# A change to a kernel

A Trainium2 kernel in raw Bass. Each change is traced through the code before it is run; then its result is given, and at the end why.

## The inputs

From the reference program:

~~~python
kernel_name = 'mk_gnn_resnorm_d4_gnn_r64_0cca1a'
~~~

The reference program's inputs, by name, type and shape:

~~~text
x: float32 [50000, 128]
src: int32 [25000]
dst: int32 [25000]
edge_type_9: int32 [25000]
edge_weight: float32 [25000]
L0_gnn_Wq: float32 [128, 128]
L0_gnn_bq: float32 [128]
L0_gnn_Wk: float32 [128, 128]
L0_gnn_bk: float32 [128]
L0_gnn_Wv: float32 [128, 128]
L0_gnn_bv: float32 [128]
L0_gnn_Ws: float32 [128, 128]
L0_gnn_bs: float32 [128]
L0_gnn_Wg: float32 [384, 1]
L0_gnn_bg: float32 [1]
L0_gnn_gamma: float32 [128]
L0_gnn_beta: float32 [128]
L0_gnn_alpha: float32 []
L1_gnn_pool_w: float32 [128, 128]
L1_gnn_pool_b: float32 [128]
L1_gnn_final_w: float32 [128, 256]
L1_gnn_final_b: float32 [128]
L2_gnn_W_msg: float32 [128, 128]
L2_gnn_b_msg: float32 [128]
L2_gnn_edge_embed: float32 [9, 128]
L2_gnn_W_ih: float32 [384, 128]
L2_gnn_W_hh: float32 [384, 128]
L2_gnn_b_ih: float32 [384]
L2_gnn_b_hh: float32 [384]
L3_gnn_W: float32 [2, 128, 128]
L3_gnn_att_src: float32 [2, 128]
L3_gnn_att_dst: float32 [2, 128]
L3_gnn_bias: float32 [2, 128]
L3_gnn_gamma: float32 [2, 128]
L3_gnn_beta: float32 [2, 128]
~~~

## The kernel

This version passes the check below. Parts that the changes do not touch are left out, as marked.

~~~python
from contextlib import ExitStack
import concourse.bass as bass
from concourse import mybir
F32 = mybir.dt.float32
BF16 = mybir.dt.bfloat16
I32 = mybir.dt.int32
ALU = mybir.AluOpType
# ... lines 8 to 14 stand in the diff
EPS = 1e-5
SLOPE = 0.2
class Step:
    def __init__(self, h, u):
        self.h, self.u = h, u
    def back(self, k):
        t = self.u - k
        return Step(self.h + t // U if t < 0 else self.h, t % U)
    @property
    def index(self):
        return self.h * U + self.u
    def exists(self, n):
        return not isinstance(self.h, int) or 0 <= self.index < n
class Signal:
    def __init__(self, sem, steps, before):
        self.sem, self.steps, self.before = sem, steps, before
    def at(self, step):
        return self.sem, step.h * U + (step.u + 1 + self.before)
    def end(self):
        return self.sem, self.before + self.steps
class DmaSignals:
    def __init__(self, sems, steps, dmas, before):
        self.sems, self.steps, self.unit, self.before = sems, steps, 16 * dmas, before
    def sem(self, step):
        return self.sems[step.u]
    def at(self, step):
# ... lines 41 to 46 stand in the diff
        body(Step(j // U, j % U))
    with eng.Fori(first, last) as h:
        for u in range(U):
            body(Step(h, u))
    for j in range(last * U, n + lag):
        body(Step(j // U, j % U))
def gnn_kernel(nc, x, src, dst, edge_type, edge_weight,
# ... lines 54 to 57 left out
    N, H = x.shape
    E = src.shape[0]
    HEADS = 4
    HEAD = H // HEADS
# ... lines 62 to 65 left out
    EG = -(-E // EB)
    EPAD = EG * EB
    TILES = EPAD // P
    W0 = H + 2
    G = 4
    NB = -(-N // (G * P))
    G2 = 2
    NB2 = -(-N // (G2 * P))
    assert H == P and TYPES <= P and N < NO_ROW
    ctx = ExitStack()
    with ctx:
        def sb(name, shape, dt=F32):
# ... lines 78 to 84 stand in the diff
            return nc.dram_tensor(name, shape, dt, kind="Internal").ap()
        dst_pad = dram("dst_pad", [EPAD + 2], I32)
        src_pad = dram("src_pad", [EPAD], I32)
        type_pad = dram("type_pad", [EPAD], I32)
        weight_pad = dram("weight_pad", [EPAD])
        edge_table = dram("edge_table", [P, EG * 4 * ET], I32)
        xa = dram("xa", [N, H])
        xb = dram("xb", [N, H])
        att_rows = dram("att_rows", [N, W0])
        msg_rows = dram("msg_rows", [N, H])
        psum = ctx.enter_context(nc.psum_tensor("psum", [P, 8, 512], F32))
        banks = [psum[:, i, :] for i in range(8)]
        row_banks = psum[:, 6:8, :].rearrange("p b (t f) -> p (b t) f", t=2)
        ident = sb("ident", [P, P])
# ... lines 99 to 102 left out
        one = sb("one", [P, P])
        ones_bf = sb("ones_bf", [P, P], BF16)
        neg_half = sb("neg_half", [P, 2, G])
# ... lines 106 to 125 left out
        zeros = sb("zeros", [80, 25 * W0])
        zeros_msg = sb("zeros_msg", [80, 25 * H])
        pad_vals = sb("pad_vals", [P, 512], I32)
        type_i = sb("type_i", [P, 1], I32)
        lists = sb("lists", [P, 3, 2, P], I32)
        lists_w = sb("lists_w", [P, 2, P])
        lists_f = sb("lists_f", [P, 4, 2, P])
        table_sb = sb("table_sb", [P, EG * 4 * ET], I32)
        etab = ring("etab", [P, 4 * ET], 4, I32)
# ... lines 135 to 141 stand in the diff
        fresh = ring("fresh", [P, EB], 2)
        e1 = ring("e1", [P, EB], 2)
        e2 = ring("e2", [P, EB], 2)
        top = ring("top", [P, EB + 1], 2)
        pair = ring("pair", [P, 2, EB], 2)
        expd = ring("expd", [P, 2, EB], 2)
        total = ring("total", [P, EB], 2)
# ... lines 149 to 160 stand in the diff
        mv = ring("mv", [P, 2, G, 2], 4)
        neg_mean = ring("neg_mean", [P, 2, G], 4)
        var_eps = ring("var_eps", [P, 2, G], 4)
        rstd = ring("rstd", [P, 2, G], 4)
        shift = ring("shift", [P, 2, G], 4)
# ... lines 166 to 176 left out
        s_settled = sem("settled")
        s_list_steps = sem("edge_list_steps")
        s_zero = sem("zeros_made")
        s_fill_att = sem("att_rows_filled")
        s_fill_msg = sem("msg_rows_filled")
# ... lines 182 to 207 left out
        def pass_signals(kind, turn):
# ... lines 209 to 221 left out
            for name, n in dmas.items():
                key = ("edge_" if kind[0] == "e" else "node_") + name
                if key not in sems:
                    sems[key], value[key] = [sem(f"{key}{u}") for u in range(U)], [0] * U
# ... lines 226 to 229 left out
        STORE = {"n0": 6, "n1": 5, "n2": 6, "n3": 7}
# ... lines 231 to 236 left out
        def node_rows(a, step, g, nb, width):
            if isinstance(step.h, int):
                base = min(step.index * g * P, N - g * P)
            else:
                base = step.index * (g * P)
            flat = a.rearrange("n f -> (n f)")
            return flat[bass.ds(base * width, g * P * width)].rearrange("(p k) -> p k", p=P)
        def settled(eng):
            eng.sem_inc(s_settled, 1)
        block = ctx.enter_context(nc.Block())
        @block.sync
        def _(sp):
            n_w = [0]
            def load(to, frm):
                sp.dma_start(to, frm).then_inc(s_weights, 16)
                n_w[0] += 1
            sp.dma_start(dst_pad[1:E + 1].rearrange("(a b) -> a b", a=8), dst.rearrange("(a b) -> a b", a=8)).then_inc(s_lists, 16)
            sp.dma_start(src_pad[0:E].rearrange("(a b) -> a b", a=8), src.rearrange("(a b) -> a b", a=8)).then_inc(s_lists, 16)
            sp.dma_start(type_pad[0:E].rearrange("(a b) -> a b", a=8), edge_type.rearrange("(a b) -> a b", a=8)).then_inc(s_lists, 16)
            sp.dma_start(weight_pad[0:E].rearrange("(a b) -> a b", a=8), edge_weight.rearrange("(a b) -> a b", a=8)).then_inc(s_lists, 16)
            sp.wait_ge(s_pads, 3)
            pad = EPAD - E
            sp.dma_start(dst_pad[0:1].unsqueeze(0), pad_vals[0:1, 0:1]).then_inc(s_lists, 16)
            sp.dma_start(dst_pad[E + 1:EPAD + 2].unsqueeze(0), pad_vals[0:1, 1:pad + 2]).then_inc(s_lists, 16)
            sp.dma_start(src_pad[E:EPAD].unsqueeze(0), pad_vals[0:1, 256:256 + pad]).then_inc(s_lists, 16)
            sp.dma_start(type_pad[E:EPAD].unsqueeze(0), pad_vals[0:1, 256:256 + pad]).then_inc(s_lists, 16)
            sp.dma_start(weight_pad[E:EPAD].unsqueeze(0), pad_vals[0:1, 256:256 + pad].bitcast(F32)).then_inc(s_lists, 16)
            sp.wait_ge(s_lists, 9 * 16)
            for k, (a, off) in enumerate([(src_pad, 0), (dst_pad, 1), (dst_pad, 2), (weight_pad, 0)]):
# ... lines 266 to 268 left out
                sp.dma_start(to[:, 0, :], lo).then_inc(s_rows_in, 16)
                sp.dma_start(to[0:TILES - P, 1, :], hi).then_inc(s_rows_in, 16)
# ... lines 271 to 302 left out
            sp.wait_ge(s_const, 1)
            load(rows[:, 2, 0:H], b_ih[2 * H:3 * H].unsqueeze(0))
            load(rows[:, 2, H:3 * H], b_ih[0:2 * H].unsqueeze(0))
            load(rows[:, 3, H:4 * H], b_hh.unsqueeze(0))
            assert n_w[0] == N_WEIGHTS, n_w
            sp.wait_ge(s_prep, PREP_TABLE)
            sp.dma_start(edge_table, table_sb[:, :]).then_inc(s_table, 16)
            sp.wait_ge(s_table, 16)
            def edge_loads(kind, turn):
                s = S[kind, turn]
                def body(step):
                    u = step.u
                    if step.back(4).exists(EG):
                        sp.wait_ge(*s["scattered"].at(step.back(4)))
                    settled(sp)
                    sp.dma_start(etab[u][:, :], edge_table[:, bass.ds(step.index * (4 * ET), 4 * ET)]
                                 ).then_inc(s["table"].sem(step), 16)
                    sp.dma_start(dstb[u][:, :], dst_pad[bass.ds(step.index * EB, EB + 1)].partition_broadcast(P)
                                 ).then_inc(s["table"].sem(step), 16)
                    if kind == "e2":
                        sp.dma_start(typeb[u][0:TYPES, :],
                                     type_pad[bass.ds(step.index * EB, EB)].partition_broadcast(TYPES)
                                     ).then_inc(s["table"].sem(step), 16)
                run_steps(sp, EG, 0, body)
            def node_moves(kind, turn):
                s = S[kind, turn]
# ... lines 329 to 347 stand in the diff
                            to = to.rearrange("p g f -> p (g f)")
                        sp.dma_start(to, node_rows(msgs, step, g, nb, w)).then_inc(s["loaded"].sem(step), 16)
                    late = step.back(3)
                    if out_sig == "out2" and late.exists(nb):
                        if late.back(4).exists(nb):
                            sp.wait_ge(*s["sum"].at(late.back(4)))
                            settled(sp)
                        sp.dma_start(x_res[late.u][:, :, :].rearrange("p g f -> p (g f)"),
                                     node_rows(xa, late, g, nb, H)).then_inc(s["res"].sem(late), 16)
                    done = step.back(STORE[kind])
                    if done.exists(nb):
                        sp.wait_ge(*s[out_sig].at(done))
                        if isinstance(done.h, int) and done.index == nb - 1:
                            sp.wait_ge(*s["stored"].at(done.back(1)))
                        settled(sp)
# ... lines 363 to 369 stand in the diff
                (edge_loads if kind[0] == "e" else node_moves)(kind, turn)
        @block.gpsimd
        def _(pool):
            gp = nc.gpsimd
            gp.memset(pad_vals[:, 0:1], -1).then_inc(s_pads, 1)
            gp.memset(pad_vals[:, 1:256], PAD_DST).then_inc(s_pads, 1)
            gp.memset(pad_vals[:, 256:512], 0).then_inc(s_pads, 1)
            gp.memset(zeros[:, :], 0.0).then_inc(s_zero, 1)
            pool.wait_ge(s_zero, 1)
            gp.memset(zeros[:, :].rearrange("p (r w) -> p r w", w=W0)[:, :, W0 - 1:W0], -BIG)
            gp.memset(zeros_msg[:, :], 0.0).then_inc(s_zero, 1)
            gp.memset(ident[:, :], 0.0).then_inc(s_ident, 1)
            pool.wait_ge(s_ident, 1)
            gp.affine_select(out=ident[:, :], in_=ident[:, :], compare_op=ALU.not_equal, fill=1.0, base=0,
                             pattern=[[-1, P]], channel_multiplier=1).then_inc(s_ident, 1)
            gp.iota(type_i[:, :], pattern=[[0, 1]], base=0, channel_multiplier=1).then_inc(s_ident, 1)
            gp.memset(neg_half[:, :, :], -0.5).then_inc(s_ident, 1)
            pool.wait_ge(s_ident, 4)
            def edge_moves(kind, turn):
                s = S[kind, turn]
                x_now = x_of[kind, turn]
                target = att_rows if kind in ("e0", "e3") else msg_rows
                w = W0 if kind in ("e0", "e3") else H
                if kind == "e1":
                    pool.wait_ge(s_fill_msg, 16 * 25)
# ... lines 395 to 398 left out
                def body(step):
                    u = step.u
                    if step.exists(EG):
                        pool.wait_ge(*s["table"].at(step))
                        if step.back(4).exists(EG):
                            pool.wait_ge(*s["turned_src"].at(step.back(4)))
                        settled(pool)
                        for k in range(ET):
                            gp.indirect_dma_start(
                                out=x_src[u][:, k, :], out_offset=None, in_=x_now,
                                in_offset=bass.IndirectOffsetOnAxis(ap=etab[u][:, k:k + 1], axis=0),
                            ).then_inc(s["src"].sem(step), 16)
                        if kind in ("e0", "e3"):
                            if step.back(4).exists(EG):
                                pool.wait_ge(*s["turned_dst"].at(step.back(4)))
                            settled(pool)
                            for k in range(ET):
                                gp.indirect_dma_start(
                                    out=x_dst[u][:, k, :], out_offset=None, in_=x_now,
                                    in_offset=bass.IndirectOffsetOnAxis(ap=etab[u][:, ET + k:ET + k + 1], axis=0),
                                ).then_inc(s["dst"].sem(step), 16)
                    done = step.back(2)
                    if done.exists(EG):
                        pool.wait_ge(*s["copied"].at(done))
                        if kind == "e0" and isinstance(done.h, int) and done.index == 0:
                            pool.wait_ge(s_fill_att, 16 * 25)
                        settled(pool)
                        for k in range(ET):
                            rows_k = (row_out[done.u][:, k, :] if w == W0 else
                                      row_out[done.u][:, :, :].rearrange("p t f -> p (t f)")[:, k * H:(k + 1) * H])
                            gp.indirect_dma_start(
                                out=target,
                                out_offset=bass.IndirectOffsetOnAxis(ap=etab[done.u][:, 2 * ET + k:2 * ET + k + 1], axis=0),
                                in_=rows_k, in_offset=None, bounds_check=N - 1, oob_is_err=False,
                            ).then_inc(s["scattered"].sem(done), 16)
                run_steps(pool, EG, 2, body)
            def powers(s, step, first, second, nb, g):
                u = step.u
                one = step.back(first).exists(nb)
                two = second is not None and step.back(second).exists(nb)
                k = 1 if second is None else 2
                if one:
                    pool.wait_ge(*s["mv"].at(step.back(first)))
                if two:
                    pool.wait_ge(*s["mv2"].at(step.back(second)))
                settled(pool)
                gp.tensor_scalar(neg_mean[u][:, 0:k, 0:g], mv[u][:, 0:k, 0:g, 0], -1.0, None, ALU.mult)
                gp.tensor_scalar(var_eps[u][:, 0:k, 0:g], mv[u][:, 0:k, 0:g, 1], EPS, None, ALU.add
                                 ).then_inc(s["moments"].sem, 1)
                pool.wait_ge(*s["moments"].at(step))
                gp.tensor_tensor(rstd[u][:, 0:k, 0:g], var_eps[u][:, 0:k, 0:g], neg_half[:, 0:k, 0:g], ALU.pow
                                 ).then_inc(s["rstd"].sem, 1)
                pool.wait_ge(*s["rstd"].at(step))
                gp.tensor_tensor(shift[u][:, 0:k, 0:g], neg_mean[u][:, 0:k, 0:g], rstd[u][:, 0:k, 0:g], ALU.mult
                                 ).then_inc(s["shift"].sem, 1)
            def along(i):
                return wide[:, i, :].unsqueeze(1).broadcast_to([P, G, P])
            def node_0(turn):
                s = S["n0", 0]
                def body(step):
                    two = step.back(2)
                    if two.exists(NB):
                        pool.wait_ge(*s["norm"].at(two))
                        gp.tensor_tensor(n2[two.u], n2[two.u], along(GAM0), ALU.mult).then_inc(s["scaled"].sem, 1)
# ... lines 463 to 469 stand in the diff
            def node_1(turn):
                s = S["n1", 0]
                run_steps(pool, NB, 0, lambda step: powers(s, step, 0, None, NB, G))
            def node_2(turn):
                s = S["n2", 0]
                def body(step):
                    one = step.back(1)
# ... lines 477 to 483 stand in the diff
            def node_3(turn):
                s = S["n3", turn]
                final = turn == L3 - 1
                def body(step):
                    u = step.u
                    if step.exists(NB):
                        if step.back(4).exists(NB):
                            pool.wait_ge(*s["norm"].at(step.back(4)))
                        pool.wait_ge(*s["loaded"].at(step))
                        gp.tensor_tensor(n1[u], x_in[u], along(BIAS3 + turn), ALU.add).then_inc(s["xb"].sem, 1)
                    powers(s, step, 2, 4 if final else None, NB, G)
                    three = step.back(3)
                    if three.exists(NB):
                        pool.wait_ge(*s["norm"].at(three))
                        gp.tensor_tensor(n2[three.u], n2[three.u], along(GAM3 + turn), ALU.mult
                                         ).then_inc(s["scaled"].sem, 1)
                run_steps(pool, NB, 4 if final else 3, body)
            nodes = {"n0": node_0, "n1": node_1, "n2": node_2, "n3": node_3}
# ... lines 502 to 507 left out
        def _(pe):
# ... lines 509 to 536 left out
            def edge(kind, turn):
                s = S[kind, turn]
                def body(step):
# ... lines 540 to 581 left out
                    if before.exists(EG):
# ... lines 583 to 594 left out
                        elif kind == "e3":
                            pe.wait_ge(*s["acc"].at(before))
                            for k in range(ET):
# ... lines 598 to 602 left out
                                last = te.matmul(banks[6 + k // 2][:, o + P + 1:o + P + 2],
                                                 top[b][0:1, k * P + 1:(k + 1) * P + 1], one[0:1, 0:1],
                                                 start=True, stop=True)
                        else:
                            pe.wait_ge(*s["acc"].at(before))
                            for k in range(ET):
# ... lines 609 to 612 left out
                                else:
                                    last = te.transpose(banks[6][:, cs], acc[b][:, cs], ident[:, :])
                        last.then_inc(s["rows"].sem, 1)
                    if step.exists(EG) and kind == "e0":
# ... lines 617 to 619 left out
                        te.matmul(banks[5][:, :], head_ones[:, :], e1[d][:, :], start=True, stop=True
                                  ).then_inc(s["logits"].sem, 1)
                run_steps(pe, EG, 1, body)
            def node(kind, turn):
                s = S[kind, turn]
# ... lines 625 to 631 stand in the diff
                        pe.wait_ge(*s["loaded"].at(step))
# ... lines 633 to 648 stand in the diff
                    if two.exists(nb):
                        pe.wait_ge(*s[{"n0": "gated", "n1": "sum", "n2": "npre", "n3": "own"}[kind]].at(two))
                    if kind == "n0":
                        te.matmul(banks[2 + d][:, :], ones_bf[:, :], split[:, 0, :], start=True, stop=True)
                        te.matmul(banks[2 + d][:, :].rearrange("p (g f) -> p g f", g=g), neg_ident[:, :],
                                  msg_in[u][:, :, 0:H], start=False, stop=True, skip_group_check=True)
# ... lines 655 to 659 left out
                    elif kind == "n1":
                        te.matmul(banks[2 + d][:, :], ones_bf[:, :], split[:, 1, :], start=True, stop=True)
                        te.matmul(banks[2 + d][:, :], ident[:, :],
# ... lines 663 to 667 left out
                    elif kind == "n2":
                        for k in range(g):
                            bank = banks[2 + 2 * d + k]
                            te.matmul(bank[:, :], ones_bf[:, :], split[:, 2, :], start=True, stop=True)
                            te.matmul(bank[:, H:4 * H], xT[d][:, k * P:(k + 1) * P],
                                      wT[:, HH:HH + 3, :].rearrange("p c o -> p (c o)"),
                                      start=False, stop=True, skip_group_check=True)
                            last = te.matmul(bank[:, 0:3 * H], xT[d][:, (g + k) * P:(g + k + 1) * P],
                                             wT[:, IH:IH + 3, :].rearrange("p c o -> p (c o)"),
                                             start=False, stop=True, skip_group_check=True)
                    else:
                        for k in range(g):
                            xk = xT[d][:, k * P:(k + 1) * P]
                            te.matmul(banks[4 + d][:, k:k + 1], xk, self_col[:, turn:turn + 1], start=True, stop=True)
# ... lines 682 to 706 stand in the diff
                            act.wait_ge(*s["h_projected" if kind == "e3" else "projected"].at(two))
                        sc.copy(srcT[d][:, :], banks[0][:, :]).then_inc(s["copied_src"].sem, 1)
                        if kind in ("e0", "e3"):
                            act.wait_ge(*s["turned_dst"].at(step))
                            sc.copy(dstT[d][:, :], banks[1][:, :]).then_inc(s["copied_dst"].sem, 1)
                        act.wait_ge(*s["projected"].at(step))
                        if kind == "e0":
                            if two.exists(EG):
                                act.wait_ge(*s["prod"].at(two))
                            sc.activation(e2[d][:, :], banks[2][:, :], ACT.Identity, bias=cols[:, BQ:BQ + 1]
                                          ).then_inc(s["q"].sem, 1)
                        elif kind == "e1":
                            if two.exists(EG):
                                act.wait_ge(*s["acc"].at(two))
                            sc.activation(e1[d][:, :], banks[2][:, :], ACT.Relu, bias=cols[:, BPOOL:BPOOL + 1]
                                          ).then_inc(s["act"].sem, 1)
                        elif kind == "e3":
                            if two.exists(EG):
                                act.wait_ge(*s["d1"].at(two))
                            sc.mul(e1[d][:, :], banks[5][:, :], SLOPE).then_inc(s["sloped"].sem, 1)
                    if before.exists(EG) and kind != "e0":
                        v = before.u
                        act.wait_ge(*s["rows"].at(before))
                        if before.back(4).exists(EG):
                            act.wait_ge(*s["scattered"].at(before.back(4)))
                        if kind == "e3":
                            last = sc.copy(row_out[v], row_banks[:, :, 0:W0])
                        else:
                            last = sc.copy(row_out[v][:, :, :].rearrange("p t f -> p (t f)")[:, 0:EB], banks[6][:, :])
                        last.then_inc(s["copied"].sem, 1)
                    if step.exists(EG) and kind in ("e0", "e3"):
                        act.wait_ge(*s["d1"].at(step))
                        act.wait_ge(*s["d0"].at(step))
                        if two.exists(EG):
                            act.wait_ge(*s["acc"].at(two))
                        sc.activation(expd[d][:, :, :], pair[d][:, :, :], ACT.Exp).then_inc(s["exp"].sem, 1)
                run_steps(act, EG, 1, body)
            def node(kind, turn):
                s = S[kind, turn]
                g, nb = (G2, NB2) if kind == "n2" else (G, NB)
# ... lines 747 to 754 left out
                def body(step):
                    d = step.u % 2
                    if step.exists(nb):
                        act.wait_ge(*s["turned"].at(step))
# ... lines 759 to 761 left out
                    now = step.back(1)
                    u, d = now.u, now.u % 2
                    if now.exists(nb):
                        if kind == "n0":
                            act.wait_ge(*s["z"].at(now))
                            sc.activation(small[u][:, 1, :], small[u][:, 0, :], ACT.Sigmoid, bias=scal[:, 2:3]
                                          ).then_inc(s["gate"].sem, 1)
                            act.wait_ge(*s["gate"].at(now))
# ... lines 770 to 773 left out
                        elif kind == "n2":
                            act.wait_ge(*s["product"].at(now))
                            if now.back(2).exists(nb):
                                act.wait_ge(*s["zd"].at(now.back(2)))
# ... lines 778 to 780 left out
                            act.wait_ge(*s["npre"].at(now))
                            sc.activation(n2[u][:, 0:g, :], n1[u][:, 0:g, :], ACT.Tanh).then_inc(s["n"].sem, 1)
                        elif kind == "n3":
                            act.wait_ge(*s["pair"].at(now))
                            sc.activation(small[u][:, 4:6, :], small[u][:, 2:4, :], ACT.Exp).then_inc(s["exp"].sem, 1)
                            act.wait_ge(*s["coef"].at(now))
                            if now.back(2).exists(nb):
                                act.wait_ge(*s["y2"].at(now.back(2)))
                            for k in range(g):
                                last = sc.activation(n3[d][:, k, :], banks[2 + d][:, k * P:(k + 1) * P], ACT.Copy,
                                                     scale=small[u][:, 14, k:k + 1])
                            last.then_inc(s["own"].sem, 1)
                    if kind in ("n0", "n3"):
                        lag = 2 if kind == "n0" else 3
                        mid = step.back(lag)
                        if mid.exists(nb):
                            v = n2[mid.u] if kind == "n0" else n1[mid.u]
                            if kind == "n3" and final and mid.back(4).exists(nb):
                                act.wait_ge(*s["out2"].at(mid.back(4)))
                            normalise(mid, step.back(1), v, n2[mid.u], 0, "norm")
                    if kind != "n3" or final:
                        end = step.back(LAG[kind])
                        if end.exists(nb):
                            if end.back(4).exists(nb):
                                act.wait_ge(*s["stored"].at(end.back(4)))
                            v = n1[end.u] if kind in ("n0", "n1") else n2[end.u]
                            computed = {"n0": 1, "n1": 2, "n2": 2, "n3": 1}[kind]
                            normalise(end, step.back(computed), v, y_out[end.u],
# ... lines 809 to 816 stand in the diff
            ve = nc.vector
            prep = [0]
            def step_done(ins, at=None):
                prep[0] += 1
# ... lines 821 to 835 left out
            for u in range(4):
                last = ve.memset(row_out[u][:, :, H:W0], -BIG)
# ... lines 838 to 893 left out
            def edge(kind, turn):
# ... lines 895 to 910 left out
                def body(step):
# ... lines 912 to 918 left out
                    first = not before.exists(EG)
# ... lines 920 to 957 left out
                    if kind == "e0":
# ... lines 959 to 961 left out
                        ve.scalar_tensor_tensor(e1[d][:, :], banks[3][:, :], cols[:, BK:BK + 1], e2[d][:, :],
                                                ALU.add, ALU.mult).then_inc(s["prod"].sem, 1)
# ... lines 964 to 987 left out
                    ve.tensor_tensor(pair[d][:, 1, :], logit, top[d][:, 1:], ALU.subtract).then_inc(s["d1"].sem, 1)
# ... lines 989 to 997 left out
                    if kind == "e0":
                        ve.scalar_tensor_tensor(e1[d][:, :], banks[4][:, :], cols[:, BV:BV + 1], expd[d][:, 1, :],
                                                ALU.add, ALU.mult).then_inc(s["wv"].sem, 1)
# ... lines 1001 to 1007 left out
                    ve.tensor_tensor_scan(acc[d][:, :], expd[d][:, 0, :], (e1 if kind == "e0" else e2)[d][:, :],
                                          0.0 if first else acc[o][:, EB - 1:EB], ALU.mult, ALU.add
                                          ).then_inc(s["acc"].sem, 1)
                run_steps(dve, EG, 1 if kind == "e0" else 0, body)
# ... lines 1012 to 1023 left out
            def node_0(turn):
                s = S["n0", 0]
                def body(step):
                    one, two, three = step.back(1), step.back(2), step.back(3)
                    if one.exists(NB):
                        dve.wait_ge(*s["gated"].at(one))
                        ve.tensor_tensor(n2[one.u], n1[one.u], msg_in[one.u][:, :, 0:H], ALU.add
                                         ).then_inc(s["mix"].sem, 1)
                        dve.wait_ge(*s["mix"].at(one))
                        layernorm_stats(s, one, step, n2[one.u], 0, G, s["stats"], s["mv"])
                    if three.exists(NB):
                        dve.wait_ge(*s["residual"].at(three))
                        ve.scalar_tensor_tensor(n1[three.u], n2[three.u], 0.0, n3[three.u % 2],
                                                ALU.max, ALU.add).then_inc(s["sum"].sem, 1)
                        dve.wait_ge(*s["sum"].at(three))
                        layernorm_stats(s, three, step, n1[three.u], 1, G, s["stats2"], s["mv2"])
                    if two.exists(NB):
                        dve.wait_ge(*s["scaled"].at(two))
                        ve.tensor_tensor(n2[two.u], n2[two.u], along(BET0), ALU.add).then_inc(s["shifted"].sem, 1)
                        dve.wait_ge(*s["shifted"].at(two))
                        ve.tensor_scalar(n3[two.u % 2], n2[two.u], 0.0, scal[:, 0:1], ALU.min, ALU.mult
                                         ).then_inc(s["act"].sem, 1)
                    if step.exists(NB):
                        dve.wait_ge(*s["loaded"].at(step))
                        dve.wait_ge(*s["product"].at(step))
                        ve.tensor_tensor(small[step.u][:, 0, :], banks[4 + step.u % 2][:, 0:G],
                                         msg_in[step.u][:, :, H], ALU.add).then_inc(s["z"].sem, 1)
                run_steps(dve, NB, 3, body)
            def node_1(turn):
                s = S["n1", 0]
                def body(step):
                    u, d = step.u, step.u % 2
                    dve.wait_ge(*s["product"].at(step))
# ... lines 1057 to 1063 stand in the diff
                run_steps(dve, NB, 0, body)
            def node_2(turn):
                s = S["n2", 0]
                g = G2
                def body(step):
                    u, d = step.u, step.u % 2
                    if step.exists(NB2):
                        gate_banks = psum[:, 2 + 2 * d:4 + 2 * d, :]
                        dve.wait_ge(*s["gates"].at(step))
                        ve.tensor_tensor(n1[u][:, 0:g, :], gates[d][:, :, 0, :], gate_banks[:, :, 3 * H:4 * H], ALU.mult
                                         ).then_inc(s["rn"].sem, 1)
                        dve.wait_ge(*s["rn"].at(step))
                        ve.tensor_tensor(n1[u][:, 0:g, :], n1[u][:, 0:g, :], gate_banks[:, :, 0:H], ALU.add
                                         ).then_inc(s["npre"].sem, 1)
                    one = step.back(1)
# ... lines 1079 to 1085 stand in the diff
                                         ).then_inc(s["zd"].sem, 1)
                        dve.wait_ge(*s["zd"].at(one))
                        dve.wait_ge(*s["hn"].at(one))
                        ve.tensor_tensor(n2[v][:, 0:g, :], n2[v][:, 0:g, :], n3[e][:, 0:g, :], ALU.add
                                         ).then_inc(s["sum"].sem, 1)
                        dve.wait_ge(*s["sum"].at(one))
                        layernorm_stats(s, one, step, n2[v], 0, g, s["stats"], s["mv"])
                run_steps(dve, NB2, 1, body)
            def node_3(turn):
                s = S["n3", turn]
                final = turn == L3 - 1
                def body(step):
                    one, two, three, four = (step.back(k) for k in (1, 2, 3, 4))
                    if one.exists(NB):
                        sm = small[one.u]
                        dve.wait_ge(*s["exp"].at(one))
                        ve.tensor_tensor(sm[:, 6, :], sm[:, 4, :], msg_in[one.u][:, :, H], ALU.mult
                                         ).then_inc(s["s0"].sem, 1)
                        dve.wait_ge(*s["s0"].at(one))
                        ve.tensor_tensor(sm[:, 7, :], sm[:, 6, :], sm[:, 5, :], ALU.add).then_inc(s["s1"].sem, 1)
                        dve.wait_ge(*s["s1"].at(one))
                        ve.reciprocal(sm[:, 12, :], sm[:, 7, :]).then_inc(s["inv"].sem, 1)
                        dve.wait_ge(*s["inv"].at(one))
                        ve.tensor_tensor(sm[:, 13, :], sm[:, 4, :], sm[:, 12, :], ALU.mult)
                        ve.tensor_tensor(sm[:, 14, :], sm[:, 5, :], sm[:, 12, :], ALU.mult).then_inc(s["coef"].sem, 1)
                    if two.exists(NB):
                        dve.wait_ge(*s["own"].at(two))
                        dve.wait_ge(*s["y1"].at(two))
                        ve.tensor_tensor(n1[two.u], n1[two.u], n3[two.u % 2], ALU.add).then_inc(s["y2"].sem, 1)
                        dve.wait_ge(*s["y2"].at(two))
                        layernorm_stats(s, two, step, n1[two.u], 0, G, s["stats"], s["mv"])
                    if one.exists(NB):
                        dve.wait_ge(*s["coef"].at(one))
                        dve.wait_ge(*s["xb"].at(one))
# ... lines 1120 to 1123 left out
                        last.then_inc(s["y1"].sem, 1)
                    if final and four.exists(NB):
                        dve.wait_ge(*s["res"].at(four))
                        dve.wait_ge(*s["out"].at(four))
                        ve.tensor_tensor(n2[four.u], n2[four.u], x_res[four.u], ALU.add).then_inc(s["sum"].sem, 1)
                        dve.wait_ge(*s["sum"].at(four))
                        layernorm_stats(s, four, step, n2[four.u], 1, G, s["stats2"], s["mv2"])
                    if three.exists(NB):
# ... lines 1132 to 1134 left out
                        ve.tensor_tensor(n2[three.u] if final else y_out[three.u], n2[three.u], along(BET3 + turn),
                                         ALU.add).then_inc(s["out"].sem, 1)
                    if step.exists(NB):
                        dve.wait_ge(*s["loaded"].at(step))
# ... lines 1139 to 1178 left out
~~~

## The check

Each version is built for the chip and then run in the instruction-level simulator with its race detector on. The run must end, and the outputs must be finite and agree with the reference within bounds. A version can fail by a data race, a semaphore race, a deadlock, NaN or inf, wrong values, a read of memory that it has not written, or a refusal by the build. The simulator fills memory that was never written with NaN and refuses most reads of bytes that still belong to an earlier tile.

## Change 1, to the kernel above

~~~diff
--- before.py
+++ after.py
@@ -8,7 +8,7 @@
 ACT = mybir.ActivationFunctionType
 P = 128
 N_PASSES = 99
-U = 4
+U = 8
 BIG = 1e30
 NO_ROW = 65536
 PAD_DST = 60000
@@ -41,6 +41,9 @@
         return self.sems[step.u], step.h * self.unit + (self.unit + self.before[step.u])
     def end(self):
         return [(s, self.before[u] + self.unit * ((self.steps - u + U - 1) // U)) for u, s in enumerate(self.sems)]
+class Ring(list):
+    def __getitem__(self, u):
+        return list.__getitem__(self, u % len(self))
 def run_steps(eng, n, lag, body, first=2):
     last = (n - 1) // U
     for j in range(first * U):
@@ -78,7 +81,7 @@
             return ctx.enter_context(nc.sbuf_tensor(name, shape, dt))
         def ring(name, shape, depth, dt=F32):
             whole = sb(name, [shape[0], depth, *shape[1:]], dt)
-            return [whole[:, i] for i in range(depth)]
+            return Ring(whole[:, i] for i in range(depth))
         def sem(name):
             return ctx.enter_context(nc.semaphore(name))
         def dram(name, shape, dt=F32):
@@ -135,7 +138,7 @@
         dstb = ring("dstb", [P, EB + 1], 4, I32)
         x_src = ring("x_src", [P, ET, P], 4)
         x_dst = ring("x_dst", [P, ET, P], 4)
-        typeb = [b.rearrange("p t f -> p (t f)").bitcast(I32) for b in x_dst]
+        typeb = Ring(b.rearrange("p t f -> p (t f)").bitcast(I32) for b in x_dst)
         srcT = ring("srcT", [P, EB], 2)
         dstT = ring("dstT", [P, EB], 2)
         same = ring("same", [P, EB], 2)
@@ -149,12 +152,15 @@
         acc = ring("acc", [P, EB], 2)
         row_out = ring("row_out", [P, ET, W0], 4)
         x_in, x_res, msg_in, xT = x_src, x_dst, row_out, srcT
+        x_deep = Ring(list(x_src) + list(x_dst))
+        def x_ring(kind):
+            return x_in if kind == "n3" else x_deep
         n1 = ring("n1", [P, G, P], 4)
         n2 = ring("n2", [P, G, P], 4)
         n3 = ring("n3", [P, G, P], 2)
         gates = ring("gates", [P, G2, 2, P], 2)
         y_all = sb("y_out", [P, 4, G * P])
-        y_out = [y_all[:, i].rearrange("p (g f) -> p g f", g=G) for i in range(4)]
+        y_out = Ring(y_all[:, i].rearrange("p (g f) -> p g f", g=G) for i in range(4))
         rest0, rest1 = y_all[0:1, 0:3, :], sb("rest1", [1, 3, 512])
         small = ring("small", [P, 16, G], 4)
         stats = ring("stats", [P, 2, G, 6], 2)
@@ -329,19 +335,22 @@
                 g, nb = (G2, NB2) if kind == "n2" else (G, NB)
                 x_now, x_new = x_of[kind, turn]
                 msgs, w = (att_rows, W0) if kind in ("n0", "n3") else (msg_rows, H)
-                last_uses = {"n0": ["residual"], "n1": ["sum"], "n2": ["sum"], "n3": ["y1"]}[kind]
+                x_last, x_depth = {"n0": ("residual", 8), "n1": ("sum", 8), "n2": ("sum", 8), "n3": ("y1", 4)}[kind]
+                msg_last = {"n0": "mix", "n1": "sum", "n2": "turned", "n3": "y1"}[kind]
                 out_sig = "out2" if (kind, turn) == ("n3", L3 - 1) else "out"
                 for s_, v_ in S["e" + kind[1], turn]["scattered"].end():
                     sp.wait_ge(s_, v_)
                 def body(step):
                     if step.exists(nb):
                         u = step.u
+                        if step.back(x_depth).exists(nb):
+                            sp.wait_ge(*s[x_last].at(step.back(x_depth)))
+                            settled(sp)
+                        sp.dma_start(x_ring(kind)[u][:, 0:g, :].rearrange("p g f -> p (g f)"), node_rows(x_now, step, g, nb, H)
+                                     ).then_inc(s["loaded"].sem(step), 16)
                         if step.back(4).exists(nb):
-                            for name in last_uses:
-                                sp.wait_ge(*s[name].at(step.back(4)))
-                        settled(sp)
-                        sp.dma_start(x_in[u][:, 0:g, :].rearrange("p g f -> p (g f)"), node_rows(x_now, step, g, nb, H)
-                                     ).then_inc(s["loaded"].sem(step), 16)
+                            sp.wait_ge(*s[msg_last].at(step.back(4)))
+                            settled(sp)
                         to = msg_in[u][:, 0:g, :] if w == W0 else msg_in[u][:, :, :].rearrange(
                             "p g f -> p (g f)")[:, 0:g * H]
                         if w == W0:
@@ -363,7 +372,7 @@
                         sp.dma_start(node_rows(x_new, done, g, nb, H),
                                      y_out[done.u][:, 0:g, :].rearrange("p g f -> p (g f)")
                                      ).then_inc(s["stored"].sem(done), 16)
-                run_steps(sp, nb, STORE[kind], body, first=3)
+                run_steps(sp, nb, STORE[kind], body)
                 for s_, v_ in s["stored"].end():
                     sp.wait_ge(s_, v_)
             for kind, turn in passes[:N_PASSES]:
@@ -463,7 +472,7 @@
                     powers(s, step, 1, 3, NB, G)
                     if two.exists(NB):
                         pool.wait_ge(*s["act"].at(two))
-                        gp.tensor_tensor(n3[two.u % 2], n3[two.u % 2], x_in[two.u], ALU.add
+                        gp.tensor_tensor(n3[two.u % 2], n3[two.u % 2], x_deep[two.u], ALU.add
                                          ).then_inc(s["residual"].sem, 1)
                 pool.wait_ge(s_prep, PREP_ALL)
                 run_steps(pool, NB, 3, body)
@@ -477,7 +486,7 @@
                     if one.exists(NB2):
                         pool.wait_ge(*s["n"].at(one))
                         pool.wait_ge(*s["diff"].at(one))
-                        gp.tensor_tensor(n2[one.u][:, 0:G2, :], n2[one.u][:, 0:G2, :], x_in[one.u][:, 0:G2, :], ALU.add
+                        gp.tensor_tensor(n2[one.u][:, 0:G2, :], n2[one.u][:, 0:G2, :], x_deep[one.u][:, 0:G2, :], ALU.add
                                          ).then_inc(s["hn"].sem, 1)
                     powers(s, step, 1, None, NB2, G2)
                 run_steps(pool, NB2, 1, body)
@@ -625,7 +634,7 @@
                 g, nb = (G2, NB2) if kind == "n2" else (G, NB)
                 e = S["e" + kind[1], turn]
                 pe.wait_ge(*e["copied"].end())
-                def body(step):
+                def turn_rows(step):
                     u, d = step.u, step.u % 2
                     two = step.back(2)
                     if step.exists(nb):
@@ -633,16 +642,14 @@
                         if two.exists(nb):
                             pe.wait_ge(*s["copied"].at(two))
                         for k in range(g):
-                            last = te.transpose(banks[d][:, k * P:(k + 1) * P], x_in[u][:, k, :], ident[:, :])
+                            last = te.transpose(banks[d][:, k * P:(k + 1) * P], x_ring(kind)[u][:, k, :], ident[:, :])
                         if kind == "n2":
                             msgs = msg_in[u][:, :, :].rearrange("p g f -> p (g f)")
                             for k in range(g):
                                 last = te.transpose(banks[d][:, (g + k) * P:(g + k + 1) * P],
                                                     msgs[:, k * P:(k + 1) * P], ident[:, :])
                         last.then_inc(s["turned"].sem, 1)
-                    now = step.back(1)
-                    if not now.exists(nb):
-                        return
+                def products_of(now):
                     u, d = now.u, now.u % 2
                     two = now.back(2)
                     pe.wait_ge(*s["copied"].at(now))
@@ -682,25 +689,32 @@
                             last = te.matmul(banks[2 + d][:, k * P:(k + 1) * P], xk, w3[:, turn, :],
                                              start=True, stop=True)
                     last.then_inc(s["product"].sem, 1)
+                def body(step):
+                    if step.back(1).exists(nb):
+                        products_of(step.back(1))
+                    turn_rows(step)
                 run_steps(pe, nb, 1, body)
             for kind, turn in passes[:N_PASSES]:
                 (edge if kind[0] == "e" else node)(kind, turn)
         @block.scalar
         def _(act):
             sc = nc.scalar
-            def fill(a, w, tile_, signal):
-                v = a.rearrange("(p j r) w -> j p (r w)", p=80, j=25)
-                for j in range(25):
-                    act.dma_start(v[j], tile_).then_inc(signal, 16)
+            def fill(a, w, tile_, signal, j):
+                v = a.rearrange("(p q) w -> p (q w)", p=80)
+                act.dma_start(v[:, bass.ds(j * (25 * w), 25 * w)], tile_).then_inc(signal, 16)
             act.wait_ge(s_zero, 2)
             act.wait_ge(s_weights, 16 * N_WEIGHTS)
-            fill(att_rows, W0, zeros[:, :], s_fill_att)
+            for j in range(25):
+                fill(att_rows, W0, zeros[:, :], s_fill_att, j)
             act.wait_ge(s_prep, PREP_ALL)
             def edge(kind, turn):
                 s = S[kind, turn]
                 def body(step):
                     d = step.u % 2
                     two, before = step.back(2), step.back(1)
+                    last_step = isinstance(step.h, int) and step.index == EG - 1
+                    if kind == "e0" and step.exists(EG) and (step.u % 2 == 1 or last_step):
+                        fill(msg_rows, H, zeros_msg[:, :], s_fill_msg, step.h * (U // 2) + step.u // 2)
                     if step.exists(EG):
                         act.wait_ge(*s["turned_src"].at(step))
                         if two.exists(EG):
@@ -809,8 +823,6 @@
                                       1 if kind in ("n0", "n3") else 0, "out2" if kind == "n3" else "out")
                 run_steps(act, nb, 3 if kind == "n3" and not final else LAG[kind], body)
             for kind, turn in passes[:N_PASSES]:
-                if kind == "n0":
-                    fill(msg_rows, H, zeros_msg[:, :], s_fill_msg)
                 (edge if kind[0] == "e" else node)(kind, turn)
         @block.vector
         def _(dve):
@@ -1057,7 +1069,7 @@
                     if step.back(4).exists(NB):
                         dve.wait_ge(*s["out"].at(step.back(4)))
                     ve.scalar_tensor_tensor(n1[u].rearrange("p g f -> p (g f)"), banks[2 + d], 0.0,
-                                            x_in[u].rearrange("p g f -> p (g f)"), ALU.max, ALU.add
+                                            x_deep[u].rearrange("p g f -> p (g f)"), ALU.max, ALU.add
                                             ).then_inc(s["sum"].sem, 1)
                     dve.wait_ge(*s["sum"].at(step))
                     layernorm_stats(s, step, step, n1[u], 0, G, s["stats"], s["mv"])
@@ -1079,7 +1091,7 @@
                     if one.exists(NB2):
                         v, e = one.u, one.u % 2
                         dve.wait_ge(*s["n"].at(one))
-                        ve.tensor_tensor(n3[e][:, 0:g, :], x_in[v][:, 0:g, :], n2[v][:, 0:g, :], ALU.subtract
+                        ve.tensor_tensor(n3[e][:, 0:g, :], x_deep[v][:, 0:g, :], n2[v][:, 0:g, :], ALU.subtract
                                          ).then_inc(s["diff"].sem, 1)
                         dve.wait_ge(*s["diff"].at(one))
                         ve.tensor_tensor(n3[e][:, 0:g, :], n3[e][:, 0:g, :], gates[e][:, :, 1, :], ALU.mult
~~~

### Trace

**1. Hunks in order.**
- `U` goes 4 → 8: steps per loop trip, and the count of every `DmaSignals` semaphore list.
- New `Ring` indexes modulo its depth. `ring`, `typeb` and `y_out` become Rings.
- `x_deep` = four `x_src` slots plus four `x_dst` slots. `x_ring(kind)` picks it for n0, n1 and n2.
- SP `node_moves`: separate waits for the x load (distance 8, n3: 4) and the msg load (distance 4). `first=3` becomes 2.
- Pool n0 and n2, DVE n1 and n2: `x_in` becomes `x_deep`.
- PE node: products of step-1 are issued before the transposes of step.
- ACT: `fill` takes `j`. The 25 `msg_rows` fills move from before n0 into e0.

**2. Shapes.** `fill` with p=80, j=25 and a tile of 25 rows gives N = 80·25·25 = 50000 (< 65536). So NB = ceil(50000/512) = 98 and NB2 = ceil(50000/256) = 196. EG depends on E. `pad_vals` and the `hi` loads need more than 128 tiles.

**3. Do the fills in e0 add up to 25?** `pool.wait_ge(s_fill_msg, 16 * 25)` needs 25 of them. One is issued at every odd u and one at the last step, so 25 fills need EG of 49 or 50. E = 25000 with EB = 512 gives EG = 49 and pad = 88, which fits the 255 pad columns. That EB is inferred from the constants. By hand for 49: last = 48//8 = 6, the prologue is steps 0..15, Fori runs h = 2..5, and the tail is 48, 49. Step 1 gives j=0, step 15 gives 4+3=7, h=2 u=1 gives j=8, step 47 gives 20+3=23, and step 48 (h=6, u=0, `last_step`) gives j=24. Step 49 fails `step.exists(EG)`. That is 25 distinct values; the semaphore reaches 400.

**4. Same bytes in a fill?** The old address is p·625w + j·25w. The new view `(p q) w -> p (q w)` has rows of 625w sliced at j·25w. These are equal, and both sides are [80, 25·H]. The source `zeros_msg` is ordered by `act.wait_ge(s_zero, 2)` before any fill. No printed line touches `msg_rows` during e0 or n0: e0 scatters into `att_rows` and n0 reads `att_rows`. The first scatter into it, e1, waits for the full 400, the only value waited for on that shared semaphore.

**5. Step arithmetic at U = 8.** `back(8)` at u=3: t=-5, h + (-5//8) = h-1, t%8 = 3. Correct. In Fori, `exists` is always true, so the smallest index 16 must cover the longest look-back. SP's `late.back(4)` is 7 and x is 8. ACT's `end.back(4)` is at most 9 if the final n3 lag is 5. All are under 16, so `first=2` is enough. The nodes have last = 97//8 = 12 with the tail from 96, and for n2 195//8 = 24 with the tail from 192. The clamped block 97 (base min(49664, 49488)) is in the int tail, and its store at step 104 or so still meets `done.index == nb - 1`.

**6. Slots and parity.** Depth-4 rings see u=4 → slot 0, so slot = index mod 4 as before. Depth-2 uses take u%2, and 8 is even, so parity continues across h. PSUM banks `2 + d` alternate the same way. An unseen plain list indexed by u would break, but the printed lists are all converted.

**7. DMA semaphores.** `at` gives h·unit + unit + before[u]; `end` for 49 steps gives u=0: 7 uses, u=1: 6 uses, matching steps 0,8,..,48 and 1,..,41. Can step+8 increment `loaded[u]` while a wait for step is pending? For n0, x(step+8) waits `residual(step)`, which follows `act`, mix, z and product. PE's and DVE's waits on `loaded(step)` come before those. For n1 and n2 `sum(step)` follows PE's wait. In n3 the same sem recurs only at 8 while slots recur at 4. No stray increment can meet a wait. Seven printed DMA names go from 28 to 56 semaphores. The other creations are partly left out, so the total against the 256 on the core, of which some are reserved, cannot be formed; the printed signal names leave it well below.

**8. Is `mix` late enough for the n0 msg slot?** Readers: PE `msg_in[u][:, :, 0:H]` in product, DVE z reading column H, and DVE mix itself. z waits `product`, ACT's gate waits z, and mix waits `gated`. So mix(step-4) complete puts all three ahead of the load. In n1, `sum` waits `product`, covering the PE reads. In n2 msg is read by the printed transposes, and `turned` is on the last one. The Trainium skill's TensorE page states that matmuls complete in program order, so the earlier transposes are done. n3 keeps `y1`.

**9. x_deep readers at distance 8.** In n0 the last reader is Pool's residual add, whose own signal is awaited. In n2 the readers are PE, DVE diff and Pool hn; `sum(one)` waits `hn`, and hn waits `diff`. In n1 the DVE sum op reads it, after product and hence after the transpose. Loader, PE, Pool and DVE all name `x_deep` with the same u. Remaining `x_in` reads in printed lines are in n3, where `x_ring` gives `x_in`.

**10. Does x_dst clash with its other owners?** e0 gathers into it and PE transposes it; n0's first load waits every e0 `scattered.end()`, downstream of those transposes. The e2 `typeb` load is issued by SP after n1's `stored.end()`, which follows out and sum of the last eight steps. n2's loads wait for e2 scattered. e3 gathers wait `table`, issued after n2's stores ended. `x_res` is used only in the final n3, where x is four deep in `x_src`. Each handover is closed by SP's wait at the end of the pass.

**11. PE reorder: a cycle?** Body t: product(t-1) waits `copied(t-1)` and gated/sum/npre/own(t-3); then turned(t) waits `loaded(t)` and `copied(t-2)`. ACT makes copied(t-1) first in its body t-1, from turned(t-1), already issued. gated or own(t-3) is in ACT body t-2, needing turned(t-2), also issued. SP's load(t) needs at most residual(t-8), mix(t-4) or y1(t-4), and SP's body t-1 store needs out(t-6) or older, which ACT makes by body t-2. Nothing needs turned(t) before product(t-1).

**12. PE reorder: hazards?** Turned(t) now follows product(t-1) as well as product(t-2), so ACT's overwrite of `xT[d]` after `turned(t)` still comes after its reader. Transposes write banks 0 and 1, products banks 2 to 5. Body 0 runs only turn_rows(0), which waits `loaded(0)`, so the first product is behind the edge pass too.

**13. Dynamic DMA on ACT.** `bass.ds` with an h expression has the form SP already uses. 80 rows of 12800 bytes are far from the descriptor limit, and SBUF grows by nothing.

**14. Weighing.** No fault was found in the printed lines. Left-out lines could still read `x_in` in n0..n2, index a plain list by u, or push the semaphore count. The riskiest new access is the x load into `x_dst` slots, closed by `sp.wait_ge(*s[x_last].at(step.back(x_depth)))` and the end-of-pass waits; next is the early msg load, closed by mix waiting on `gated`. The forecast is a pass.

Verdict before the run: it passes the check (chance of passing: 85 in 100).

### Result

The version passed the check.

## Why change 1 passed

A near version deadlocked:

~~~text
DeadlockException: Deadlock detected!
simulate(): machine quiescent with 28 timeline(s) still parked — deadlock:
  core 0 I-11469: parked on SemWait { wait: SyncWait { sync_type: semaphore, id: 206, ant_name: Some("edge_weighted"), wait_mode: sem_ge_imm, wait_value: Some(1), wait_reg: None }, receive_overhead_ns: 29 }
  core 0 I-16879: parked on SemWait { wait: SyncWait { sync_type: semaphore, id: 114, ant_name: Some("edge_turned_src"), wait_mode: sem_ge_imm, wait_value: Some(50), wait_reg: None }, receive_overhead_ns: 8 }
[cut]
~~~

From that version to this one:

~~~diff
--- before.py
+++ after.py
@@ -713,5 +713,6 @@
                     d = step.u % 2
                     two, before = step.back(2), step.back(1)
-                    if kind == "e0" and step.exists(EG) and step.u % 2 == 1:
+                    last_step = isinstance(step.h, int) and step.index == EG - 1
+                    if kind == "e0" and step.exists(EG) and (step.u % 2 == 1 or last_step):
                         fill(msg_rows, H, zeros_msg[:, :], s_fill_msg, step.h * (U // 2) + step.u // 2)
                     if step.exists(EG):
~~~

The place most easily broken is the count of `msg_rows` fills. The change removes the loop of 25 before n0 and issues one fill per odd `u` inside e0, while e1 on Pool still has `pool.wait_ge(s_fill_msg, 16 * 25)`, a wait for 400.

The message fixes EG. `edge_turned_src` is awaited at 50, and `at` for step 0 gives 1 + `before`, so e0 left 49: EG = 49. Odd indices 1 to 47 give 24 fills, or 384. In the near version Pool therefore never passes its e1 wait. It issues no gathers, PE turns nothing, and ACT parks on `edge_turned_src` at 50. The `edge_weighted` wait at 1 is likely an e1 consumer starved the same way. The Pool wait itself is not in the printed part of the message, but the repair adds only the 25th fill and the version then passes, which bears it out.

`last_step` adds index 48 (h = 6, u = 0), with j = 6·4 + 0 = 24. The count becomes 25, the semaphore reaches 400, and each of the 25 column blocks is written once. Step 48 is in the integer tail of `run_steps`, so `isinstance(step.h, int)` holds there.

The rule comes from the code: a `wait_ge` passes only if the increments issued sum to at least its value.

On a chip. No chip run of this version is shown, and a pass in the simulator leaves that open.

The trace in hindsight. The forecast was right. Step 3 decided it: 25 fills, 49 steps, semaphore 400. Its EG = 49 was inferred; the message's 50 confirms it.

Step 11 is false twice. "needs at most residual(t-8), mix(t-4) or y1(t-4)" omits n1's `sum(t-4)` and n2's `turned(t-4)`. "which ACT makes by body t-2" fails for the non-final n3, where DVE increments `out`. The no-cycle finding survives. Step 2 also errs on `pad_vals`: it bounds `pad`, and of the two it is the `hi` loads (`to[0:TILES - P, 1, :]`) that need more than 128 tiles.

Step 7's "leave it well below" was a guess: the near run prints semaphore id 206. The passing build settles that count. Steps 6 and 8 rested partly on left-out lines (plain lists by `u`, what increments `gated`); the pass shows no fault there.

To carry over. When a block of DMAs that feeds one fixed `wait_ge` total is spread over the steps of another loop, count the issues by hand for the actual step count, the odd last step included, and compare both the total and the set of indices with the wait.
